# A change to a kernel

A Trainium2 kernel in Tile. Each change is traced through the code before it is run; then its result is given, and at the end why.

## The inputs

From the reference program:

~~~python
kernel_name = 'mk_xattn_ffn_d2_seqx_r4_1a9d7b'
~~~

The reference program's inputs, by name, type and shape:

~~~text
x: float32 [4, 512, 512]
ctx_1024: float32 [4, 512, 256]
L0_xattn_in_proj_w: float32 [512, 256]
L0_xattn_conv_w: float32 [512, 4]
L0_xattn_conv_b: float32 [512]
L0_xattn_x_proj_w: float32 [48, 512]
L0_xattn_dt_proj_w: float32 [512, 16]
L0_xattn_dt_proj_b: float32 [512]
L0_xattn_A_log: float32 [512, 16]
L0_xattn_D: float32 [512]
L0_ffn_gate_weight: float32 [64, 512]
L0_ffn_gate_up_proj: float32 [64, 384, 512]
L0_ffn_down_proj: float32 [64, 512, 192]
L0_ffn_similarity: float32 [64, 64]
L1_xattn_Wq: float32 [512, 2048]
L1_xattn_Wk: float32 [256, 2048]
L1_xattn_Wv: float32 [256, 2048]
L1_xattn_Wo: float32 [2048, 512]
L1_xattn_gq: float32 [128]
L1_xattn_gk: float32 [128]
L1_ffn_w1: float32 [2048, 512]
L1_ffn_w2: float32 [512, 2048]
~~~

## The kernel

This version passes the check below. Parts that the changes do not touch are left out, as marked.

~~~python
from contextlib import ExitStack
import concourse.bass as bass
import concourse.tile as tile
from concourse import mybir
from concourse._compat import with_exitstack
from concourse.masks import make_identity
F32 = mybir.dt.float32
F16 = mybir.dt.float16
BF16 = mybir.dt.bfloat16
F8 = mybir.dt.float8e4
I16 = mybir.dt.int16
I32 = mybir.dt.int32
# ... lines 13 to 16 left out
PSUM = bass.MemoryType.PSUM
DRAM = bass.MemoryType.DRAM
P = 128
B, S, DM = 4, 512, 512
NT = B * S // P
NC = DM // P
CTX = 256
# ... lines 24 to 26 left out
E, TOPK, SEL, FI = 64, 8, 4, 192
THRESH = 0.5
FL = FI - P
ROOMS = ((352, 2), (328, 4), (312, 8), (300, 12), (292, 16), (284, 24), (276, 30), (268, 36),
         (264, 40), (256, 46), (248, 54), (240, 58), (232, E))
THREE = 40
FIRST = 3
LESS = [(m - less, end) for (m, end), less in zip(ROOMS, [m for m, _ in ROOMS[1:]] + [0])]
ROOM = [next(m for m, end in ROOMS if i < end) for i in range(E)]
BASE = [2 * i + min(i, THREE) for i in range(E + 1)]
ROWS = [sum(ROOM[:i]) for i in range(E + 1)]
NB = BASE[E]
# ... lines 39 to 45 stand in the diff
class Common:
    def __init__(self, tc, pool):
        nc = tc.nc
        self.tc, self.nc, self.pool = tc, nc, pool
        self.ident = pool.tile([P, P], F32, name="ident")
        make_identity(nc, self.ident)
        self.ones = pool.tile([P, P], F32, name="ones")
        nc.vector.memset(self.ones, 1.0)
        self.half = pool.tile([P, 1], F32, name="mhalf")
        nc.vector.memset(self.half, -0.5)
    def gains(self, w):
        nc, pool = self.nc, self.pool
        g = pool.tile([HD, 2], F32, name="gains")
        nc.gpsimd.dma_start(g[:, 0:1], w["gq"])
        nc.gpsimd.dma_start(g[:, 1:2], w["gk"])
        self.gkq = pool.tile([HD, 1], F32, name="gkq")
        nc.gpsimd.tensor_tensor(self.gkq, g[:, 0:1], g[:, 1:2], ALU.mult)
        nc.gpsimd.tensor_scalar(self.gkq, self.gkq, HD ** -0.5, None, ALU.mult)
def rsqrt(nc, pool, out, v, tag):
    shape = list(out.shape)
    r = pool.tile(shape, F32, name=f"rs_r_{tag}", tag=f"rs_r_{tag}")
    t = pool.tile(shape, F32, name=f"rs_t_{tag}", tag=f"rs_t_{tag}")
# ... lines 68 to 73 left out
def layernorm_stats(nc, pool, xs, tag):
    n = len(xs)
    mv = pool.tile([P, n, 2], F32, name=f"mv_{tag}", tag=f"mv_{tag}")
    for i, x in enumerate(xs):
        st = pool.tile([P, 6], F32, name=f"st_{tag}", tag=f"st_{tag}")
# ... lines 79 to 85 left out
class Plan:
    def __init__(self):
        self.steps, self.count, self.now = [], 0, 0
    def at(self, time, f, *a):
        self.steps.append((time, self.count, f, a))
        self.count += 1
    def run(self):
        while self.steps:
            step = min(self.steps, key=lambda x: x[:2])
            self.steps.remove(step)
            self.now, _, f, a = step
            f(*a)
class Stats:
    def __init__(self, cm, x_all, pool, work):
        self.cm, self.x_all, self.work = cm, x_all, work
        self.all = [pool.tile([P, 2, 4], F32, name=f"s_all{i}") for i in range(NT // 2)]
        self.rstd, self.nmr = ([t[:, :, k] for t in self.all] for k in (2, 3))
    def pair(self, i):
        nc = self.cm.nc
        mv, rstd, nmr = self.all[i], self.rstd[i], self.nmr[i]
        for t in range(2):
            st = self.work.tile([P, 6], F32, name="s_st")
            nc.vector.bn_stats(st, self.x_all[:, 2 * i + t, :])
# ... lines 109 to 114 left out
class Gate:
    W = E + SEL
    def __init__(self, cm, x_all, w, dr, const, work, rows, turned, psum, stats):
        self.cm, self.x_all, self.dr, self.stats = cm, x_all, dr, stats
        self.work, self.rows, self.turned, self.psum = work, rows, turned, psum
# ... lines 120 to 125 left out
    def norm(self, t):
        nc = self.nc
        n, i = divmod(t, 2)
        xn = self.s[t] = self.rows.tile([P, DM], F32, name="g_xn")
        nc.scalar.activation(xn, self.x_all[:, t, :], AF.Identity,
# ... lines 131 to 138 left out
    def take(self, t):
        if t % 2 == 0:
            self.s["xT"] = self.work.tile([P, NC, 2, P], F32, name="g_xT")
        self.nc.scalar.copy(self.s["xT"][:, :, t % 2, :], self.s.pop(t))
# ... lines 143 to 177 left out
def ssm_phase(ctx, cm, x_all, w, kv, router_stats):
    tc, nc = cm.tc, cm.nc
    pool = {n: ctx.enter_context(tc.tile_pool(name=f"a_p{n}", bufs=n)) for n in (1, 2, 3, 4, 5)}
    cp = ctx.enter_context(tc.tile_pool(name="a_const", bufs=1))
    small = ctx.enter_context(tc.tile_pool(name="a_small", bufs=2))
    dp = ctx.enter_context(tc.tile_pool(name="a_dram", bufs=1, space=DRAM))
    ps = ctx.enter_context(tc.tile_pool(name="a_ps", bufs=1, space=PSUM))
    py = ctx.enter_context(tc.tile_pool(name="a_py", bufs=1, space=PSUM))
    pda = ctx.enter_context(tc.tile_pool(name="a_pda", bufs=2, space=PSUM))
    KC = CTX // P
    NP = DS // 2
    SL = NC * NP
    R = 64
    def load_x(b):
        nc.sync.dma_start(x_all[:, b * NC:(b + 1) * NC, :],
                          w["x"][b * S:(b + 1) * S, :].rearrange("(c p) d -> p c d", p=P))
    st = {}
    def load_ctx(b, again=False):
        t = pool[2].tile([P, KC, S], F32, name="ctxb")
        nc.sync.dma_start(t, w["ctxT"][:, b * S:(b + 1) * S].rearrange("(k p) s -> p k s", p=P))
        if again:
            st[b]["ctx"] = t
            return
        st[b] = dict(ctx=t, u=[], gz=[], delta=[], du=[], bb=[], cb=[],
                     mv=small.tile([P, NC, 2], F32, name="mv"))
    winT = cp.tile([P, KC, DM], F32, name="winT")
    nc.sync.dma_start(winT, w["in_proj_wT"].rearrange("(k p) e -> p k e", p=P))
# ... lines 205 to 210 stand in the diff
        nc.scalar.dma_start(t, w[n])
    negA = cp.tile([P, NC, DS], F32, name="negA")
    nc.scalar.dma_start(negA, w["A_log"].rearrange("(c p) n -> p c n", p=P))
    xpT = cp.tile([P, NC, R], F32, name="xpT")
    nc.vector.memset(xpT[:, :, DR:R // 2], 0.0)
    for at, rows_ in ((slice(0, DR), slice(0, DR)), (slice(R // 2, R), slice(DR, DR + 2 * DS))):
        nc.scalar.dma_start(xpT[:, :, at],
                            w["x_proj_wT"][:, rows_].rearrange("(c p) k -> p c k", p=P))
# ... lines 219 to 227 left out
    bc_dram = dp.tile([B, R // 2, S], F32, name="bc_dram")
# ... lines 229 to 233 left out
    def project_in(b, c):
        s = st[b]
        s["pin"] = ps.tile([P, S], F32, name="pin")
        for k in range(KC):
            nc.tensor.matmul(s["pin"], winT[:, k, c * P:(c + 1) * P], s["ctx"][:, k, :],
                             start=k == 0, stop=k == KC - 1)
    def take_in(b):
        t = st[b]["xin"] = pool[2].tile([P, S + DC - 1], F32, name="xin", tag="dA")
        nc.vector.memset(t[:, 0:DC - 1], 0.0)
        nc.scalar.copy(t[:, DC - 1:], st[b]["pin"])
    def conv(b, c, j):
        s = st[b]
        if j == 0:
            s["pin"] = ps.tile([P, S], F32, name="pc", tag="pin")
        nc.tensor.matmul(s["pin"], taps[:, c, j, :], s["xin"][:, j:j + S], start=j == 0, stop=j == DC - 1)
    def take_conv(b, c):
        u = pool[5].tile([P, S], F32, name="u")
        nc.scalar.activation(u, st[b]["pin"], AF.Identity, bias=vecs["conv_b"][:, c:c + 1])
        st[b]["u"].append(u)
    def conv_0(c):
        s = st[0]
        pin = s["pin", c] = (py if c == 1 else ps).tile([P, S], F32, name="pin0",
                                                        tag=("pa", "yT", "pin", "pv")[c])
        for k in range(KC):
            nc.tensor.matmul(pin, winT[:, k, c * P:(c + 1) * P], s["ctx"][:, k, :],
                             start=k == 0, stop=k == KC - 1)
    def take_conv_0(c):
# ... lines 261 to 263 left out
        pin = s.pop(("pin", c))
        nc.scalar.copy(t[:, DC - 1:], pin)
        u = pool[5].tile([P, S], F32, name="u")
        nc.scalar.activation(u, pin, AF.Identity, bias=vecs["conv_b"][:, c:c + 1],
                             scale=vecs["conv_w"][:, c, DC - 1:])
        s["u"].append(u)
# ... lines 270 to 282 left out
    def stats(b, c):
        sts = small.tile([P, 6], F32, name="st_a")
        nc.vector.bn_stats(sts, x_all[:, b * NC + c, :])
# ... lines 286 to 295 left out
    def silu_gz(b):
        s = st[b]
        for c in range(NC):
            gz = pool[4].tile([P, S], F32, name="gz")
            nc.scalar.activation(gz, x_all[:, b * NC + c, :], AF.Silu, bias=s["nmr"][:, c:c + 1],
                                 scale=s["rstd"][:, c:c + 1])
            s["gz"].append(gz)
        tables(nc)
    def project(b):
        pd = st[b]["pd"] = ps.tile([R, S], F32, name="pd", tag="pa")
# ... lines 306 to 311 left out
    def rows(b, g):
        for name, row in (("bb", g * NG), ("cb", DS + g * NG)):
# ... lines 314 to 316 left out
            st[b][name].append(t)
    def dt(b, c):
        pdt = st[b]["pdt"] = ps.tile([P, S], F32, name="pdt", tag="pa")
        nc.tensor.matmul(pdt, dtT[:, c * P:(c + 1) * P], st[b]["xd"][0:DR + 1, :], start=True,
                         stop=True)
    def steps_a(b):
# ... lines 323 to 325 left out
        s["relu"] = pool[2].tile([P, S], F32, name="delta")
# ... lines 327 to 330 left out
        s = st[b]
        nc.scalar.activation(s["pdt"], s["e"], AF.Identity, bias=cm.ones[:, 0:1])
        s["ln"] = pool[1].tile([P, S], F32, name="ln", tag="yg")
        nc.scalar.activation(s["ln"], s["pdt"], AF.Ln)
    def steps_b(b):
        s = st[b]
        t, delta = s.pop("pdt"), s.pop("relu")
        nc.vector.scalar_tensor_tensor(t, t, 1.0, s["e"], ALU.subtract, ALU.subtract)
# ... lines 339 to 351 stand in the diff
    def load_wv(n):
        g = n // (S // P) % (H // HG)
        cols = slice(g * HG * HD, (g + 1) * HG * HD)
        wvs[n // (S // P)] = t = pool[2].tile([P, KC, HG * HD], F32, name="Wv")
        nc.sync.dma_start(t, w["Wv"][:, cols].rearrange("(k p) e -> p k e", p=P))
    def values(b, n, Wv):
        g, kc = divmod(n, S // P)
        pv = pvs[b, n] = ps.tile([P, HG * HD], F32, name="pv")
        at = slice(kc * P, (kc + 1) * P)
        for k in range(KC):
            nc.tensor.matmul(pv, st[b]["ctx"][:, k, at], Wv[:, k, :], start=k == 0,
                             stop=k == KC - 1)
    def take_values(b, n):
        g, kc = divmod(n, S // P)
        v = pool[2].tile([P, HG * HD], F32, name="v")
        nc.scalar.copy(v, pvs.pop((b, n)))
# ... lines 368 to 379 stand in the diff
            b, c, i = seq[q]
            dAs[q] = (pool[2].tile([P, 2, S], F32, name="dA") if early else
                      pda.tile([P, 2, S], F32, name="dA"))
            for j in range(2):
                n = 2 * i + j
                nc.scalar.activation(dAs[q][:, j, :], st[b]["delta"][c], AF.Exp,
                                     scale=negA[:, c, n:n + 1])
    def scan(q):
# ... lines 388 to 391 left out
        dA, dBu = dAs.pop(q), dBus.pop(q)
# ... lines 393 to 397 left out
    def turn_onto(yT, t, first, last):
        for lc in range(NC):
            nc.tensor.matmul(yT[:, lc, :], t[:, lc * P:(lc + 1) * P], cm.ident,
                             is_transpose=True, start=first and lc == 0, stop=last,
                             skip_group_check=True)
    def sums(q):
# ... lines 404 to 406 left out
        if i == 0:
            yTs[b, c] = py.tile([P, NC, P], F32, name="yT")
# ... lines 409 to 416 left out
    def gate(b, c):
        s = st[b]
        pg = ps.tile([P, NC, P], F32, name="pgz", tag="pa")
# ... lines 420 to 426 left out
    def result(b, c):
        t = pool[1].tile([P, NC, P], F32, name="yg")
        nc.vector.tensor_tensor(t, yTs.pop((b, c)), st[b]["gzT"], ALU.mult)
        xv = x_all[:, b * NC:(b + 1) * NC, c * P:(c + 1) * P]
        nc.gpsimd.tensor_tensor(xv, xv, t, ALU.add)
    def ahead(b, s):
# ... lines 433 to 436 left out
        if s == 20 and b + 1 < B:
            load_ctx(b + 1)
        if s == 20 and b + 1 == B:
# ... lines 440 to 448 left out
        if s in (26, 28, 30):
            rows(b, (s - 26) // 2)
    def ahead_ends(b, s):
        if s in (22, 28):
            decays((b - 1) * SL + s + 2, early=True)
# ... lines 454 to 464 left out
    keys = Keys(cm, w, kv, cm.k_small, lambda n: pool[1].tile([P, S], F32, name=f"k_{n}"),
                lambda shape, name: ps.tile(shape, F32, name=name, tag=banks[name]),
                lambda b: (st[b]["ctx"], 0))
    key_plan = {}
    def key_at(q, ends, f, *a):
        key_plan.setdefault((q, ends), []).append((f, a))
    def key_task(b, h, bank):
        banks.update(pk=bank, kpss="pv")
        keys.task(b, h)
    def plan_key(q, b, h, bank):
        key_at(q, True, key_task, b, h, bank)
        key_at(q + 2, False, keys.evict)
        key_at(q + 2, True, keys.squares)
        key_at(q + 3, False, keys.take)
    for b in range(B - 1):
        for j, (s, bank) in enumerate(((14, "pa"), (22, "pin"), (24, "pin"), (26, "pin"), (30, "pin"))):
# ... lines 481 to 489 stand in the diff
            f(*a)
    for c in range(NC):
        conv_0(c)
    for c in range(NC):
        take_conv_0(c)
        taps_0(c)
        make_taps(c)
        if c > 1:
            silu_0(c - 2)
    silu_0(2)
    silu_0(3)
    project(0)
    take_project(0)
    rows(0, 0)
    for c in range(NC):
# ... lines 505 to 521 stand in the diff
        if ahead_of:
            take_values(*last)
        decays(q + 1)
        key_steps(q, False)
        if b > 0 and q % SL == 1:
            rows(b, DS // NG - 1)
        if i == 2 and q > 2:
            result(*seq[q - 3][:2])
        scan(q)
        if i == 1:
# ... lines 532 to 537 stand in the diff
            take_gate(b, c)
        to = seq[q // NP * NP + NP][0:2] if q + NP < len(seq) else None
        if to is not None:
            if i == 3:
                steps_a(to[0])
                steps_ln(to[0])
            if i == 5:
                step_du(to[0])
        if b + 1 < B:
# ... lines 547 to 551 left out
        if q % 2:
            values((b + 1) % B, q % SL // 2, wvs[q // 8])
        elif q > 0 and not ahead_of:
            take_values(*last)
        last = (b + 1) % B, q % SL // 2
        sums(q - 1)
        if to is not None:
            if i == 2:
                dt(*to)
            if i == 4:
                steps_b(to[0])
        if b + 1 < B:
# ... lines 564 to 569 left out
    for q in (len(seq), len(seq) + 1):
        for ends in (False, True):
            key_steps(q, ends)
    assert not key_plan
    result(B - 1, NC - 1)
def bmid(ap, n):
    return ap.unsqueeze(1).to_broadcast([ap.shape[0], n, ap.shape[1]])
@with_exitstack
def moe_phase(ctx, cm, x_all, w, kv, dr, router_stats, out):
# ... lines 579 to 581 left out
    ssm_phase(cm, x_all, w, kv, router_stats)
    keep = ctx.enter_context(tc.tile_pool(name="b_keep", bufs=1))
    dp = ctx.enter_context(tc.tile_pool(name="b_dram", bufs=1, space=DRAM))
    y_dram = dp.tile([ROWS[E], DM], F32, name="y_dram")
    z_dram = dp.tile([NOV * P, DM], F32, name="z_dram")
    r = dict(wk=keep.tile([P, NT, TOPK], F32, name="wk"),
# ... lines 588 to 593 left out
    with ExitStack() as es:
# ... lines 595 to 597 left out
        keys = Keys(cm, w, kv, cm.k_small, None, None, None)
        with tc.tile_pool(name="e_w", bufs=4) as wp:
            ex = Experts(cm, w, dr, y_dram, r, wp)
            route(cm, x_all, w, dr, router_stats, r, more, late, keys, ex)
            ctx_k = ex.run(tern, more, late, keys, kv)
        order.close()
        many = nc.values_load(r["many"][0:1, 0:1], min_val=0, max_val=NOV)
        with tc.If(many > 0):
            rest(cm, x_all, w, dr["xn"], z_dram, r, many)
    with tc.manual_schedule():
        attend(cm, x_all, w, kv, y_dram, r["wk"], r["pos"], tern, late, ctx_k, keys.wk, out)
@with_exitstack
def combine(ctx, cm, x_all, y_dram, wk, pos):
    gp = ctx.enter_context(cm.tc.tile_pool(name="b_comb", bufs=8))
    for t in range(NT):
        for k in range(TOPK):
            combine_slot(cm, gp, x_all, y_dram, wk, pos, t, k)
def combine_slot(cm, pool, x_all, y_dram, wk, pos, t, k):
    nc = cm.nc
    yg = gather(nc, pool, "yg", DM, y_dram[:, :], pos[:, t, k:k + 1])
    nc.vector.scalar_tensor_tensor(x_all[:, t, :], yg, wk[:, t, k:k + 1], x_all[:, t, :],
                                   ALU.mult, ALU.add)
@with_exitstack
def route(ctx, cm, x_all, w, dr, router_stats, r, more, late, keys, ex):
    tc, nc = cm.tc, cm.nc
    cp = ctx.enter_context(tc.tile_pool(name="r_const", bufs=1))
    p2 = ctx.enter_context(tc.tile_pool(name="r_p2", bufs=2))
    p3 = ctx.enter_context(tc.tile_pool(name="r_p3", bufs=3))
    ps = ctx.enter_context(tc.tile_pool(name="r_ps", bufs=1, space=PSUM))
# ... lines 627 to 633 left out
    def small_psum(shape, dtype=F32):
        return ps.tile(shape, dtype, name="psmall")
    def iota(shape, name, pattern, mult=0, dtype=I32, long=False):
        t = late.tile(shape, dtype, name=name, tag="hq") if long else cp.tile(shape, dtype, name=name)
        gp.iota(t, pattern=pattern, base=0, channel_multiplier=mult)
        return t
    def cast(t, name, dtype=F32):
        f = c[name] = cp.tile(list(t.shape), dtype, name=name)
# ... lines 642 to 652 left out
    def made(name, shape, pattern, mult=0, dtype=F32):
        casts.append((iota(shape, f"{name}_i", pattern, mult, long=name == "bias"), name, dtype))
    def before():
# ... lines 656 to 658 left out
        casts.append((t, "before", F16))
# ... lines 660 to 667 left out
    router = Gate(cm, x_all, w, dr, cp, p2, p3, pt2, pl1, router_stats)
    nc.sync.dma_start(sim, w["similarity"])
    k_ctx = cp.tile([P, CTX // P, S], F32, name="k_ctx")
    left = [(1, h) for h in list(range(H // 2, H)) + list(range(5, H // 2))]
    left += [(b, h) for b in (2, 3) for h in range(5, H // 2)]
    banks = dict(pk="k", kpss="k")
    def load_keys():
        gp.dma_start(k_ctx, w["ctxT"][:, S:2 * S].rearrange("(k p) s -> p k s", p=P))
        keys.load(H // 2, H, late, "hid", gp)
        keys.load(5, H // 2, more, "slot_tmp", gp)
        load_ctx(2, more, "wt")
    ctx = {1: k_ctx}
# ... lines 680 to 683 left out
    def key_row(n):
# ... lines 685 to 689 left out
        kTs.append(kTs.pop(0))
        return kTs[-1]
    keys.row = key_row
    keys.psum = lambda shape, name: pl1.tile(shape, F32, name=name, tag=banks[name])
    keys.ctx = lambda b: (ctx[b], 0)
    def some_key(pk="k", kpss="g_plT"):
        banks.update(pk=pk, kpss=kpss)
        keys.task(*left.pop(0))
# ... lines 698 to 704 left out
    def count(t):
# ... lines 706 to 710 left out
        if i == 0:
            c["mT", h] = ps.tile([E, HALF, P], F16, name=f"pm{h}", tag=f"big{h}")
# ... lines 713 to 751 left out
    def remap(h):
        pm = ps.tile([P, HALF, E], F32, name=f"pc{h}", tag=f"big{h}")
# ... lines 754 to 757 left out
    def add_half():
        with nc.allow_low_precision("whole numbers up to 8"):
            vec.tensor_reduce(half_sum, chosen[:, 0:HALF, :].rearrange("p t e -> p e t"), AX.X, ALU.add)
    def ranks(h):
        pr = c["rank", h] = ps.tile([P, HALF, E], F32, name=f"pr{h}", tag=f"big{h}")
# ... lines 763 to 777 left out
        at = slice(h * HALF, (h + 1) * HALF)
# ... lines 779 to 784 left out
    def decode(h):
        at = slice(h * HALF, (h + 1) * HALF)
        v = p2.tile([P, HALF, TOPK], I32, name="v")
        vec.tensor_scalar(v, top[:, at, :], -1.0, None, ALU.add)
        for out, op, by in ((col, ALU.arith_shift_right, 7), (lin, ALU.bitwise_and, P - 1)):
            t = p2.tile([P, HALF, TOPK], I32, name="v2")
            vec.tensor_scalar(t, v, by, None, op)
# ... lines 792 to 828 left out
        c["at"] = cp.tile([E, E], F16, name="at")
        vec.tensor_scalar(c["at"], c["e"][0:E, :], place, None, ALU.is_equal)
    def weight_rows():
        pp = small_psum([P, E])
        pe.matmul(pp, c["lanes"], c["at"], start=True, stop=True)
        rows = cp.tile([P, E], F32, name="rows")
        vec.tensor_scalar(rows, pp, float(P), c["lane"], ALU.mult, ALU.add)
        vec.tensor_copy(r["widx"], rows)
    def to_places():
        ls = cp.tile([P, 3, E], F16, name="ls")
        act.copy(ls, c["list"].rearrange("p (a e) -> p a e", a=3))
        pl = ps.tile([E, 3, P], F16, name="plT", tag="big0")
# ... lines 841 to 844 left out
        pk = ps.tile([P, 3, E], F32, name="ptok", tag="big1")
        for a in range(3):
            pe.matmul(pk[:, a, :], lT[:, a, :], c["at"], start=True, stop=True)
        vec.tensor_copy(r["tok"], pk)
# ... lines 849 to 872 left out
    for t in range(2):
        ahead("take", t)
        ahead("norm", t + 2)
    for t in range(0, NT, 2):
        ahead("turn", t + 2)
        keys.squares()
        router.logits(t + 1)
        keys.take()
        ahead("take", t + 2)
# ... lines 882 to 884 left out
        ahead("take", t + 3)
        router.exps(t + 1)
        ahead("norm", t + 5)
        if 2 <= t <= 14:
            some_key(kpss="k")
            keys.evict()
# ... lines 891 to 900 left out
    keys.squares()
    keys.take()
    counts(NT - 2)
    assert not casts
    def key_ends():
        keys.squares()
        keys.take()
    def two_keys():
        some_key("g_pl")
        key_ends()
        keys.evict()
    T = 0
    plan.at(T + 0.6, some_key)
    plan.at(T + 0.6, keys.evict)
    plan.at(T + 0.7, mapping)
    plan.at(T + 0.8, two_keys)
    plan.at(T + 4.8, key_ends)
# ... lines 918 to 926 left out
    plan.at(U - 0.3, keys.evict)
    plan.at(U - 0.2, two_keys)
    plan.at(U + 0.1, key_ends)
    for t in (4, 7, 10, 13):
        plan.at(U + 1.8 * t + 3.1, some_key)
        plan.at(U + 1.8 * t + 3.1, keys.evict)
        plan.at(U + 1.8 * (t + 1) + 3.1, key_ends)
# ... lines 934 to 941 left out
    for f in (some_key, keys.evict, two_keys, key_ends):
# ... lines 943 to 945 left out
class Keys:
    KC = CTX // P
    KB = S // P
    def __init__(self, cm, w, kv, small, row, psum, ctx, direct=None):
        self.cm, self.nc, self.w, self.kv = cm, cm.nc, w, kv
        self.small, self.row, self.psum, self.ctx, self.direct = small, row, psum, ctx, direct
        self.wk = {}
        self.pk = self.sq = self.pss = None
    def load(self, h0, h1, pool, tag, queue=None):
        t = pool.tile([P, self.KC, (h1 - h0) * HD], F32, name="k_w", tag=tag)
        for h in range(h0, h1, HG):
            cols = slice(h * HD, min(h + HG, h1) * HD)
            (queue or self.nc.sync).dma_start(t[:, :, cols.start - h0 * HD:cols.stop - h0 * HD],
                                   self.w["Wk"][:, cols].rearrange("(k p) e -> p k e", p=P))
        for h in range(h0, h1):
            self.wk[h] = t[:, :, (h - h0) * HD:(h - h0 + 1) * HD]
    def task(self, b, h):
        ctx, at = self.ctx(b)
        pk = self.psum([HD, S], "pk")
        for k in range(self.KC):
            self.nc.tensor.matmul(pk, self.wk[h][:, k, :], ctx[:, k, at:at + S], start=k == 0,
                                  stop=k == self.KC - 1)
        self.pk = b, h, pk
    def evict(self):
        if self.pk is None:
            return
        b, h, pk = self.pk
        sq, kT = self.row("sq"), self.row("kT")
        self.nc.scalar.activation(sq, pk, AF.Square)
        self.nc.scalar.activation(kT, pk, AF.Copy, scale=self.cm.gkq)
        self.nc.sync.dma_start(self.kv["k"][b, h], kT)
        self.pk, self.sq = None, (b * H + h, sq)
    def squares(self):
        if self.sq is None:
            return
        i, sq = self.sq
        pss = self.psum([P, self.KB], "kpss")
        for j in range(self.KB):
            self.nc.tensor.matmul(pss[:, j:j + 1], sq[:, j * P:(j + 1) * P], self.cm.ones[:, 0:1],
                                  start=True, stop=True)
        self.sq, self.pss = None, (i, pss)
    def take(self):
        if self.pss is None:
            return
        i, pss = self.pss
        if self.direct is None:
            ms = self.small.tile([P, self.KB], F32, name="k_ms")
        else:
            ms, self.direct = self.direct[:, 0:self.KB], self.direct[:, self.KB:]
        self.nc.scalar.activation(ms, pss, AF.Copy, bias=EPS, scale=1.0 / HD)
        if self.direct is None:
            self.nc.sync.dma_start(self.kv["ms"][:, i * self.KB:(i + 1) * self.KB], ms)
        self.pss = None
# ... lines 999 to 1004 left out
class Expert:
    def __init__(self, cm, wp, sp, yp, ps, pg, po, w, xn_dram):
        self.cm, self.nc = cm, cm.nc
        self.wp, self.sp, self.yp, self.ps, self.pg, self.po = wp, sp, yp, ps, pg, po
# ... lines 1009 to 1050 left out
        at = slice(2 * P, 2 * P + n)
# ... lines 1052 to 1073 left out
    def down(self, s, outs):
        nc, n, h, wd, W = self.nc, s["n"], s["h"], s["wd"], DM // 2
        rows = [slice(j * P, j * P + m) for j, m in enumerate(n)]
# ... lines 1077 to 1104 left out
class Experts:
    def __init__(self, cm, w, dr, y_dram, r, wp):
        self.cm, self.w, self.dr, self.y_dram, self.r, self.wp = cm, w, dr, y_dram, r, wp
        self.st = [{} for _ in range(E)]
# ... lines 1109 to 1124 left out
    def run_in(self, ctx, tern, more, late, keys, kv):
        cm, ex, st = self.cm, self.ex, self.st
        tc = cm.tc
        ex.sp = ctx.enter_context(tc.tile_pool(name="e_s", bufs=2))
        ex.yp = ctx.enter_context(tc.tile_pool(name="e_y", bufs=3))
        ex.ps = ctx.enter_context(tc.tile_pool(name="e_ps", bufs=2, space=PSUM))
        ex.pg = ctx.enter_context(tc.tile_pool(name="e_pg", bufs=3, space=PSUM))
        ex.po = ctx.enter_context(tc.tile_pool(name="e_po", bufs=3, space=PSUM))
        ex.tp = ctx.enter_context(tc.tile_pool(name="e_xt", bufs=1))
# ... lines 1134 to 1143 left out
        for i in range(E + 2):
# ... lines 1145 to 1155 left out
            if i >= 2:
                ends = list(range(ROWS[i - 2], ROWS[i - 1], P)) + [ROWS[i - 1]]
# ... lines 1158 to 1166 left out
    ctx = {}
    for b, tag in ((2, "Th"), (3, "hq")):
        ctx[b] = late.tile([P, CTX // P, S], F32, name="k_ctx", tag=tag)
# ... lines 1170 to 1172 left out
def slot_tasks(cm, dr, kv, r, pool, ps):
# ... lines 1174 to 1181 left out
    def rooms():
# ... lines 1183 to 1193 left out
        first = c["first"] = pool.tile([E, 1], F32, name="s_first")
# ... lines 1195 to 1231 left out
        at = slice(q * NC, (q + 1) * NC)
# ... lines 1233 to 1249 left out
            vec.tensor_tensor(codes, codes, bmid(c["first"], NT), ALU.add)
# ... lines 1251 to 1262 left out
            vec.tensor_reduce(r["wk"][:, :, k:k + 1], tmp, AX.X, ALU.add)
# ... lines 1264 to 1266 left out
        vec.tensor_tensor(r["wk"], r["wk"], f, ALU.mult)
        vec.tensor_scalar(f, top, -1.0, 0.0, ALU.add, ALU.max)
        vec.tensor_copy(r["pos"], f)
    KB = S // P
# ... lines 1271 to 1278 left out
    def key_norms(step):
# ... lines 1280 to 1288 left out
        else:
# ... lines 1290 to 1292 left out
            rows = pool.tile([P, P], F32, name="krows")
# ... lines 1294 to 1308 left out
def rest(ctx, cm, x_all, w, xn_dram, z_dram, r, many):
    tc, nc = cm.tc, cm.nc
    vec, gp = nc.vector, nc.gpsimd
    cp = ctx.enter_context(tc.tile_pool(name="o_const", bufs=1))
    p2 = ctx.enter_context(tc.tile_pool(name="o_p2", bufs=2))
    shape = [P, NT, TOPK]
    def iota(shape, name, pattern, mult=0, dtype=F32):
# ... lines 1316 to 1328 left out
    with tc.tile_pool(name="o_ps", bufs=1, space=PSUM) as ps:
        ends = []
# ... lines 1331 to 1385 left out
        for name, op, by in (("blk", ALU.arith_shift_right, 7), ("lin", ALU.bitwise_and, P - 1)):
            ti = cp.tile(shape, I32, name=f"o_{name}_i")
            vec.tensor_scalar(ti, rowi, by, None, op)
            f = cp.tile(shape, F32, name=f"o_{name}")
            vec.tensor_copy(f, ti)
            parts.append(f)
        ptok = ps.tile([P, NOV], F32, name="o_ptok")
# ... lines 1393 to 1403 left out
        vec.tensor_scalar(done, iota_b[0:E, :], ends[1], None, ALU.is_ge)
        pe = ps.tile([P, NOV], F32, name="o_pe")
        nc.tensor.matmul(pe, cm.ones[0:E, :], done, start=True, stop=True)
        rows = cp.tile([P, NOV], F32, name="o_rows")
        vec.tensor_scalar(rows, pe, float(E - 1), None, ALU.min)
        vec.tensor_scalar(rows, rows, float(P), lane, ALU.mult, ALU.add)
        vec.tensor_copy(widx, rows)
# ... lines 1411 to 1415 left out
    ps = ctx.enter_context(tc.tile_pool(name="o_eps", bufs=1, space=PSUM))
    pg = ctx.enter_context(tc.tile_pool(name="o_pg", bufs=3, space=PSUM))
    ex = Expert(cm, wp, wp, wp, ps, pg, ps, w, xn_dram)
    with tc.For_i(0, many, 1) as i:
        at = wp.tile([P, 2], I32, name="o_at")
# ... lines 1421 to 1427 left out
    combine(cm, x_all, z_dram, wo, pos)
class Ternary:
    def __init__(self, cm, keep, w):
        self.cm, self.w = cm, w
# ... lines 1432 to 1436 left out
    def tasks(self, pool, ps):
        cm, nc = self.cm, self.cm.nc
# ... lines 1439 to 1450 left out
        loads = [(n, c) for n in range(2) for _ in range(2) for c in range(2 * NC)]
        ready = []
        def fetch():
            if loads:
                ready.append(load(*loads.pop(0)))
# ... lines 1456 to 1459 left out
        def mean(n):
            one = pool.tile([P, 1], F32, name="wone")
            nc.vector.tensor_reduce(one, self.part[n], AX.X, ALU.add)
            def left():
                pm = ps.tile([P, 1], F32, name="pm", tag="pt")
# ... lines 1465 to 1485 left out
def attend(ctx, cm, x_all, w, kv, y_dram, wk, pos, tern, late, ctx_k, wk_k, out):
# ... lines 1487 to 1493 left out
    W4 = HG * HD
    KB = S // P
    NG4 = H // HG
    half = pool[1].tile([P, HG], F32, name="half")
    nc.vector.memset(half, -0.5)
    groups = [(b, g) for b in range(B) for g in range(NG4)]
    heads = [(b, g, h) for b, g in groups for h in range(HG)]
    xnTs, st = {}, {}
    ks, vs, eTs, oTs, es = {}, {}, {}, {}, {}
    rows = [(t, k) for t in range(NT) for k in range(TOPK)]
    ygs = []
    def fetch(n, into=None):
        for _ in range(n):
            t, k = rows.pop(0)
# ... lines 1508 to 1511 left out
            ygs.append((yg, t, k))
    def add(n):
        for _ in range(n):
            yg, t, k = ygs.pop(0)
            nc.vector.scalar_tensor_tensor(x_all[:, t, :], yg, wk[:, t, k:k + 1], x_all[:, t, :],
                                           ALU.mult, ALU.add)
    def stats(t, name):
        sts = small.tile([P, 6], F32, name=f"st_{name}")
        nc.vector.bn_stats(sts, x_all[:, t, :])
# ... lines 1521 to 1526 left out
        st[name, t] = mv, rstd
    def normed(t, name):
        mv, rstd = st.pop((name, t))
        xn = st[name, t] = pool[1].tile([P, DM], F32, name=f"xn_{name}")
        nc.vector.tensor_scalar(xn, x_all[:, t, :], mv[:, 0:1], rstd, ALU.subtract, ALU.mult)
# ... lines 1532 to 1547 left out
    def load_o(b, g, h0=0, h1=HG):
        s = st[b, g]
        if h0 == 0:
            s["Wo"] = pool[2].tile([P, HG, DM], F32, name="Wo")
# ... lines 1552 to 1554 left out
    def load_kv(n):
        if n < len(heads):
            b, g, h = heads[n]
            kT = pool[3].tile([HD, S], F32, name="kT")
            nc.sync.dma_start(kT, kv["k"][b, g * HG + h])
            rk = pool[2].tile([HD, S], F32, name="rk")
            first = (b * H + g * HG + h) * KB
            r = kv["r"][first:first + KB, :].rearrange("n p -> (n p)")
            nc.sync.dma_start(rk, r.unsqueeze(0).to_broadcast([HD, S]))
            vs[n] = pool[4].tile([P, KB, HD], F32, name="v")
            nc.sync.dma_start(vs[n], kv["v"][b, g, :, :, h * HD:(h + 1) * HD])
            ks[n] = kT, rk
    def norm_k(n, by=nc.gpsimd):
        if n < len(heads):
            kT, rk = ks[n]
            by.tensor_tensor(kT, kT, rk, ALU.mult)
            ks[n] = kT
    def queries(b, g, i):
        s = st[b, g]
        pq = pmm.tile([P, HG, HD], F32, name="pq", tag="pmm")
# ... lines 1575 to 1577 left out
        sq = pool[1].tile([P, HG, HD], F32, name="sq")
        nc.scalar.activation(sq, pq, AF.Square)
        s["q"] = pq, sq
    def norm_q(b, g):
        pq, sq = st[b, g]["q"]
        ms = small.tile([P, HG], F32, name="qms")
        nc.vector.tensor_reduce(ms, sq, AX.X, ALU.add)
        rq = small.tile([P, HG], F32, name="rq")
        nc.gpsimd.tensor_scalar(ms, ms, 1.0 / HD, EPS, ALU.mult, ALU.add)
        nc.gpsimd.tensor_tensor(rq, ms, half, ALU.pow)
        st[b, g]["q"] = pq, rq
    def scale_q(b, g):
        pq, rq = st[b, g]["q"]
        qn = st[b, g]["q"] = pool[1].tile([P, HG, HD], F32, name="qn")
        nc.vector.tensor_tensor(qn, pq, rq.unsqueeze(2).to_broadcast([P, HG, HD]), ALU.mult)
    def turn_q(b, g, i):
        s = st[b, g]
        if i == 0:
            s["qT"] = pool[2].tile([HD, HG, S], F32, name="qT")
        qn = s.pop("q")
        pt = ptr.tile([P, HG, P], F32, name="pqt", tag="pt")
        for h in range(HG):
# ... lines 1600 to 1617 left out
    def by_dma(n, i):
        if not HG <= n < len(heads) - 1:
            return False
        return i < (3 if n < len(heads) - HG else 2)
    def split(n, i):
        e, _ = es.pop((n, i))
# ... lines 1624 to 1634 left out
        at = slice(i * P, (i + 1) * P)
# ... lines 1636 to 1644 left out
    def join_q(b, g, i):
        s = st[b, g]
        if i == 0:
            s["qT"] = pool[2].tile([HD, HG, S], F32, name="qT")
        join_planes(s["qT"][:, :, :], turned.pop((b, g, "q", i)), i)
    def turn(n, i):
        if n not in eTs:
            eTs[n] = pool[1].tile([P, KB, S], F32, name="eT")
        e, _ = es.pop((n, i))
# ... lines 1654 to 1657 left out
    def values(n):
        po = pav.tile([HD, S], F32, name="po")
# ... lines 1660 to 1662 left out
        oTs[n] = pool[7].tile([HD, S], F32, name="oT")
        nc.scalar.copy(oTs[n], po)
    def project(j, i, pool=pmm, tag="pmm"):
        b, g = groups[j]
        px = pool.tile([P, DM], F32, name="px", tag=tag)
        for h in range(HG):
            nc.tensor.matmul(px, oTs[j * HG + h][:, i * P:(i + 1) * P], st[b, g]["Wo"][:, h, :],
                             start=h == 0, stop=h == HG - 1)
        st["px", i] = px
    def take_projected(j, i):
        xv = x_all[:, groups[j][0] * NC + i, :]
        nc.vector.tensor_tensor(xv, xv, st.pop(("px", i)), ALU.add)
    NH = DH // P
    CH = 512
# ... lines 1677 to 1739 left out
        at = slice(n * CH, (n + 1) * CH)
# ... lines 1741 to 1753 left out
    def ffn_y(t):
        *_, de = ff.pop(t)
        po = ff.pop(("po", t))
        y = ff[t] = pool[1].tile([P, DM], F32, name="y", tag="sq" if t >= NT - NC else "y")
        nc.vector.scalar_tensor_tensor(y, po, de, x_all[:, t, :], ALU.mult, ALU.add)
# ... lines 1759 to 1761 left out
    def put(where, u, f, *a):
        where.setdefault(u, []).append((f, *a))
    last = len(groups) - 1
    for n, (b, g, h) in enumerate(heads):
        j = n // HG
        u = n * KB
        if j < last and j > 0:
# ... lines 1769 to 1772 left out
            if h < HG - 1:
# ... lines 1774 to 1777 left out
        if j < last and j > 0 and h == HG - 1:
# ... lines 1779 to 1786 left out
        at = n % H
        if b + 1 < B:
# ... lines 1789 to 1799 left out
        if b > 0 and h == 1:
# ... lines 1801 to 1807 left out
            for k, at in enumerate((8, 9, 12, 12)):
# ... lines 1809 to 1821 left out
    n_ms = len(KEYS_LATE) * KB
    ms = pool[1].tile([P, n_ms], F32, name="k_ms")
    def key_row(n):
        if n == "sq":
            return pool[2].tile([P, S], F32, name="k_sq", tag="planes")
        return pool[7].tile([P, S], F32, name=f"k_{n}", tag="oT")
    def key_bank(shape, name):
        if name == "kpss":
            return pav.tile(shape, F32, name=name, tag="po")
        return psc.tile(shape, F32, name=name, tag="psc")
# ... lines 1832 to 1843 stand in the diff
    for n in range(NC * TOPK):
        at = n % 16 - KB
        if n >= 16 and 0 <= at < KB:
            at = -1
        later(START + n * GAP, fetch, 1, places[at] if at >= 0 else None)
        later(START + n * GAP + FLIGHT, add, 1)
    left = list(KEYS_LATE)
    def key_task():
        keys.task(*left.pop(0))
        keys.evict()
    def key_ends():
        keys.squares()
        keys.take()
    def some_keys():
        keys.task(*left.pop(0))
        keys.squares()
        keys.evict()
        keys.take()
    for i in range(H // 2):
        later(2.6 * i, some_keys)
    later(FRONT + 0.4, key_ends)
    for i in range(NC):
        end = START + ((i + 1) * TOPK - 1) * GAP + FLIGHT
        later(end + 0.1, stats, i, "c")
        later(end + 2.3, normed, i, "c")
        at = FRONT + i * WINDOW
        later(at, turn_x, i)
        later(at + 0.5, key_task)
        later(at + 2.2, queries, 0, 0, i)
        later(at + 5.6, key_ends)
        later(at + 6.4, norm_q, 0, 0)
# ... lines 1875 to 1885 stand in the diff
        if i < KB - 2:
            later(at + 15, turn, 0, i)
    for f, n, time in ((load_q, 0, 9.5), (load_kv, 0, 14.5), (load_q, 1, 17.5), (load_kv, 1, 44),
                       (load_kv, 2, 50)):
        later(time, f, n)
    for n in range(3):
        later(FRONT + (0, 2.5, 3.2)[n] * WINDOW + 9, norm_k, n, nc.vector)
    def last_norms():
        rsqrt(nc, small, ms, ms, "late")
    def last_keys():
        pr = ptr.tile([n_ms, P], F32, name="pkr", tag="pt")
        nc.tensor.transpose(pr, ms, cm.ident)
# ... lines 1898 to 1906 stand in the diff
    load_q(2)
    load_o(0, 0)
    load_kv(3)
    put(back, KB * 3 + 4, last_norms)
    put(back, KB * 5 + 4, last_keys)
    for u in range(KB, len(heads) * KB + 2):
        n, i = divmod(u, KB)
        if n < len(heads):
# ... lines 1915 to 1917 left out
        before, landed = divmod(u - 2, KB), divmod(u - 3, KB)
        behind = i == 1 and n < len(heads) - HG
# ... lines 1920 to 1940 left out
    t0 = (B - 1) * NC
    def first(i):
# ... lines 1943 to 1947 left out
    def inner(i):
# ... lines 1949 to 1953 left out
        for k in (0, 2, 1, 3):
            part, to = (x[:, k * CH:(k + 1) * CH] for x in (hid, hq))
            if k == 2:
                nc.gpsimd.tensor_scalar(part, part, sc, MAGIC, ALU.mult, ALU.add)
                nc.gpsimd.tensor_scalar(to, part, -MAGIC, 1.0, ALU.add, ALU.mult)
            else:
                nc.vector.tensor_scalar(part, part, sc, MAGIC, ALU.mult, ALU.add)
                if k == 0:
                    nc.gpsimd.tensor_scalar(to, part, -MAGIC, 1.0, ALU.add, ALU.mult)
                else:
                    nc.scalar.activation(to, part, AF.Copy, bias=-MAGIC)
    def rows_out(i):
        t = t0 + i
        *_, de = ff.pop(t)
# ... lines 1968 to 1970 left out
        nc.gpsimd.tensor_tensor(y, y, x_all[:, t, :], ALU.add)
# ... lines 1972 to 1974 left out
    first(0)
    rows_in(0)
    ffn_xT(t0)
    first(1)
    first(2)
# ... lines 1980 to 1989 left out
    first(3)
# ... lines 1991 to 2012 left out
def whole(ctx, tc, io):
    nc = tc.nc
    keep = ctx.enter_context(tc.tile_pool(name="keep", bufs=1))
    x_all = keep.tile([P, NT, DM], F32, name="x_all")
    cm = Common(tc, keep)
    dp = ctx.enter_context(tc.tile_pool(name="kv", bufs=1, space=DRAM))
    kv = dict(v=dp.tile([B, H // HG, P, S // P, HG * HD], F32, name="v_dram"),
              k=dp.tile([B, H, HD, S], F32, name="k_dram"),
              ms=dp.tile([P, B * H * (S // P)], F32, name="ms_dram"),
              r=dp.tile([B * H * (S // P), P], F32, name="r_dram"))
    dr = dict(xn=dp.tile([B * S, DM], F32, name="xn_dram"),
              z=dp.tile([NT, P, 3, Gate.W], F32, name="z_dram"))
    cm.k_small = ctx.enter_context(tc.tile_pool(name="k_small", bufs=2))
    stats = Stats(cm, x_all, keep, cm.k_small)
    moe_phase(cm, x_all, io, kv, dr, stats, io["out"])
def kernel(**inputs):
# ... lines 2029 to 2031 left out
    def get(name):
        return np.asarray(inputs[name])
# ... lines 2034 to 2038 left out
    arrays = {
        "x": get("x").reshape(B * S, DM),
        "ctxT": get("ctx_1024").reshape(B * S, CTX).T,
# ... lines 2042 to 2057 left out
        "Wk": get(c + "Wk"),
        "Wv": get(c + "Wv"),
        "Wo": get(c + "Wo"),
        "gq": get(c + "gq").reshape(HD, 1),
        "gk": get(c + "gk").reshape(HD, 1),
# ... lines 2063 to 2067 left out
    io = {n: nc.dram_tensor(n, v.shape, mybir.dt.from_np(v.dtype), kind="ExternalInput").ap()
          for n, v in arrays.items()}
    io["out"] = nc.dram_tensor("out", (B * S, DM), F32, kind="ExternalOutput").ap()
# ... lines 2071 to 2073 left out
    return r.results[0]["out"].reshape(B, S, DM)
~~~

## The check

Each version is built for the chip and then run in the instruction-level simulator with its race detector on. The run must end, and the outputs must be finite and agree with the reference within bounds. A version can fail by a data race, a semaphore race, a deadlock, NaN or inf, wrong values, a read of memory that it has not written, or a refusal by the build. The simulator fills memory that was never written with NaN and refuses most reads of bytes that still belong to an earlier tile. Tile gives a tile its slot at its first write; tiles of one tag take their slots in the order in which the code first writes them, while other ready work may be reordered; a deadlock over slots is found when the kernel is built. The race detector takes semaphore waits and drains, with what follows from them, as order. Queue order serves between TensorE's matmuls and transposes, except in the row-tile case below; on another engine it does not order a compute instruction's write after an earlier compute instruction's read, whatever the distance. It also counts as data races, when nothing orders them, two engines on one PSUM bank and 32-partition quadrant, reads included; two matmuls from different row tiles of one tiling mode into one bank and quadrant; and two Pool instructions in which different Q7 cores both read or both write the same 16 partitions, the cores being counted from each operand's start partition. A wait on an engine's compute instruction covers its earlier compute instructions. Most reads of SBUF or PSUM bytes last written under another tensor's name are refused, padding included.

## Change 1, to the kernel above

~~~diff
--- before.py
+++ after.py
@@ -39,7 +39,8 @@
 NOV = (B * S * TOPK - (ROOM[-1] - P + 1)) // P
 H, HD = 16, 128
 HG = 4
-KEYS_LATE = [(b, h) for b in (2, 3) for h in range(8, H)]
+EARLY = 3
+KEYS_LATE = [(b, h) for b in (2, 3) for h in range(8, H - EARLY * (b == 3))]
 DH = 2048
 RESET = 1e30
 MAGIC = 12582912.0
@@ -205,6 +206,9 @@
     load_ctx(0)
     load_x(0)
     load_ctx(1)
+    wk_first = pool[2].tile([P, KC, EARLY * HD], F32, name="k_w", tag="Wv",
+                            padded_shape=[P, KC, HG * HD])
+    nc.sync.dma_start(wk_first, w["Wk"][:, 0:EARLY * HD].rearrange("(k p) e -> p k e", p=P))
     vecs = {}
     for n, shape in (("conv_w", [P, NC, DC]), ("conv_b", [P, NC]), ("D", [P, NC])):
         t = vecs[n] = cp.tile(shape, F32, name=f"v_{n}")
@@ -339,13 +343,13 @@
         nc.vector.tensor_tensor(t, s["ln"], t, ALU.subtract)
         nc.vector.tensor_tensor(delta, delta, t, ALU.add)
         s["delta"].append(delta)
-    def step_du(b):
+    def step_du(b, by=nc.gpsimd):
         s = st[b]
         c = len(s["du"])
         delta = s["delta"][c]
         du = pool[2].tile([P, S], F32, name="du")
-        nc.gpsimd.tensor_tensor(du, delta, s["u"][c], ALU.mult)
-        nc.gpsimd.memset(delta[:, 0:1], RESET)
+        by.tensor_tensor(du, delta, s["u"][c], ALU.mult)
+        by.memset(delta[:, 0:1], RESET)
         s["du"].append(du)
     VT = H // HG * (S // P)
     pvs, wvs = {}, {}
@@ -368,12 +372,12 @@
         nc.sync.dma_start(kv["v"][b, g, :, kc, :], v)
     seq = [(b, c, i) for b in range(B) for c in range(NC) for i in range(NP)]
     dBus, dAs, hcs, yTs = {}, {}, {}, {}
-    def inputs(q):
+    def inputs(q, by=nc.gpsimd):
         if q < len(seq):
             b, c, i = seq[q]
             j = i % 2 * 2
             dBus[q] = pool[3].tile([P, 2, S], F32, name="dBu")
-            nc.gpsimd.tensor_tensor(dBus[q], st[b]["bb"][i // 2][:, j:j + 2, :],
+            by.tensor_tensor(dBus[q], st[b]["bb"][i // 2][:, j:j + 2, :],
                                     st[b]["du"][c].unsqueeze(1).to_broadcast([P, 2, S]), ALU.mult)
     def decays(q, early=False):
         if q < len(seq) and q not in dAs:
@@ -481,9 +485,10 @@
             key_at(b * SL + s - 3, False, keys.load, j, j + 1, pool[2], "k_w")
             plan_key(b * SL + s, b + 1, j, bank)
     last_q = (B - 1) * SL
-    for h in range(H):
-        plan_key(last_q + 2 * h, 0, h, "pin")
-    for h, q in ((0, last_q - 8), (HG, last_q + 6), (2 * HG, last_q + 8), (3 * HG, last_q + 16)):
+    ends = [(0, h) for h in range(EARLY, H)] + [(B - 1, h) for h in range(H - EARLY, H)]
+    for i, (b, h) in enumerate(ends):
+        plan_key(last_q + 2 * i, b, h, "pin")
+    for h, q in ((0, last_q - 8), (HG, last_q), (2 * HG, last_q + 2), (3 * HG, last_q + 10)):
         key_at(q, True, keys.load, h, h + HG, pool[2], "dA")
     def key_steps(q, ends):
         for f, a in key_plan.pop((q, ends), ()):
@@ -505,17 +510,38 @@
         stats(0, c)
     norm(0)
     dt(0, 0)
+    firsts = []
+    for h in range(EARLY):
+        at = iter((NT - 2 * h - 2, NT - 2 * h - 1))
+        k = Keys(cm, w, kv, cm.k_small, lambda n, at=at: x_all[:, next(at), :],
+                 lambda shape, name, h=h: (py if name == "pk" and h == 1 else ps).tile(
+                     shape, F32, name=name,
+                     tag="pv" if name == "kpss" else "yT" if h == 1 else "pin"),
+                 lambda b: (st[b]["ctx"], 0))
+        k.wk[h] = wk_first[:, :, h * HD:(h + 1) * HD]
+        firsts.append(k)
+    for h in range(2):
+        firsts[h].task(0, h)
     steps_a(0)
     steps_ln(0)
-    steps_b(0)
-    step_du(0)
-    decays(0)
-    decays(1)
-    inputs(0)
-    inputs(1)
     load_wv(0)
     for g in range(1, DS // NG):
         rows(0, g)
+    firsts[0].evict()
+    firsts[0].squares()
+    firsts[2].task(0, 2)
+    firsts[1].evict()
+    firsts[0].take()
+    firsts[1].squares()
+    steps_b(0)
+    step_du(0, nc.vector)
+    decays(0)
+    firsts[2].evict()
+    firsts[1].take()
+    firsts[2].squares()
+    decays(1)
+    inputs(0, nc.vector)
+    inputs(1)
     for q, (b, c, i) in enumerate(seq):
         inputs(q + 2)
         ahead_of = b + 1 < B and q % 2 == 0 and q > 0
@@ -532,6 +558,7 @@
             direct(b, c)
         if q == 0:
             silu_gz(0)
+            firsts[-1].take()
         if q % SL == 8 and b + 1 < B:
             load_x(b + 1)
         if i == 2:
@@ -1832,12 +1859,11 @@
     keys = Keys(cm, w, kv, small, key_row, key_bank,
                 lambda b: (ctx_k[b], 0), direct=ms)
     keys.wk = wk_k
-    first = KEYS_LATE[0][1]
     steps = []
     def later(time, f, *a):
         steps.append((time, len(steps), f, a))
     START, GAP, FLIGHT = 3.0, 1.35, 6.0
-    FRONT, WINDOW = 21.0, 14.5
+    FRONT, WINDOW = 21.0, 12.0
     wide = [pool[1].tile([P, KB, S], F32, name="yg_first", tag="eT")]
     wide += [pool[2].tile([P, HG, DM], F32, name="yg_more", tag="Wo") for _ in range(2)]
     places = [t[:, k] for t in wide for k in range(KB)]
@@ -1875,11 +1901,12 @@
         later(at + 6.5, queries, 0, 1, i)
         later(at + 8.5, scale_q, 0, 0)
         later(at + 10, turn_q, 0, 0, i)
-        later(at + 10.4, key_task)
+        if i < NC - EARLY:
+            later(at + 10.4, key_task)
         later(at + 10.8, norm_q, 0, 1)
         later(at + 12.1, scores, 0, i)
         later(at + 12.9, scale_q, 0, 1)
-        later(at + 13, key_ends)
+        later(at + 12.2, key_ends)
         later(at + 14, turn_q, 0, 1, i)
         if i < KB - 1:
             later(at + 14.7, weights, 0, i)
@@ -1898,9 +1925,10 @@
         rows = pool[1].tile([n_ms, P], F32, name="k_rows", tag="xn_d")
         nc.scalar.copy(rows, pr)
         for b in (2, 3):
-            at = (b * H + first) * KB
-            nc.sync.dma_start(kv["r"][at:at + n_ms // 2, :],
-                              rows[(b - 2) * n_ms // 2:(b - 1) * n_ms // 2, :])
+            at = [i for i, (c, _) in enumerate(KEYS_LATE) if c == b]
+            to = (b * H + KEYS_LATE[at[0]][1]) * KB
+            nc.sync.dma_start(kv["r"][to:to + len(at) * KB, :],
+                              rows[at[0] * KB:(at[-1] + 1) * KB, :])
     for *_, f, a in sorted(steps, key=lambda x: x[:2]):
         f(*a)
     assert not left
~~~

### Trace

1. Hunks in order.
- Constants: `EARLY = 3`; `KEYS_LATE` drops (3, 13..15) and goes from 16 to 13 entries.
- `wk_first`: new tile in `pool[2]`, tag "Wv", shape [128, 2, 384] padded to [128, 2, 512], loaded on `nc.sync`.
- `step_du` and `inputs` gain an engine argument.
- Key plan of the last sequence: (0, 3..15), then (3, 13..15); `keys.load` times move to `last_q`, +2, +10 (tag "dA").
- Prologue: three `Keys` objects; rows are `x_all` tiles; PSUM tags "pin", "yT", "pv"; `load_wv(0)` and `rows` move ahead of `steps_b(0)`.
- `firsts[-1].take()` at q == 0.
- `attend`: `first` removed, `WINDOW` 14.5 to 12.0, second `key_task` only for i < 1, `key_ends` at +12.2.
- `last_keys`: new ranges into `kv["r"]`.

2. Constants. `sums(q - 1)`, the test `i == 5` and `s in (22, 28)` fit NP = 8, SL = 32; `values` uses `q % SL // 2` up to 15 = VT − 1, which agrees. So `last_q` = 96 and `len(seq)` = 128. NT = 16, NC = 4, KB = 4.

3. Coverage of keys. Batch 0: heads 0..2 by `firsts`, 3..15 by `ends`. Batch 3: heads 0..4 by the loop over `range(B - 1)`, 5..7 in `route`, 8..12 late, 13..15 by `ends`. Each is computed once. `ends` has 16 entries, tasks at q = 96..126, last `take` at 129, inside `(len(seq), len(seq) + 1)`; `assert not key_plan` holds. Do the batch-3 tasks find `st[3]["ctx"]`? They run at q = 122, 124, 126. "ctxb" has two slots: ctx 3 is written at q = 84, and ctx 0 is reloaded (`again`) under `s == 20 and b + 1 == B`, whose body is left out. Batch-0 tasks start at q = 96, so both tiles are live in the last sequence in two slots, and no later load is printed. `st[3]["ctx"]` is intact.

4. Weight loads in "dA" (two slots). Head h of batch 0 runs at q = 96 + 2(h − 3). Group 0 (loaded q = 88) serves head 3 at 96. Group 1 (loaded 96) serves 98..104. Group 2 (loaded 98) takes group 0's slot, whose last read is at 96: free. It serves 106..112. Group 3 (loaded 106) takes group 1's slot, last read at 104; head 12 first reads it at 114, and (3, 15) last at 126. At q = 96 the task was registered before the load, and reads `wk[3]` from group 0. The early decays in "dA" occur at s = 22, 28 of sequences with `b + 1 < B`, unchanged, as is the load at 88. No third live tile, no stale weight.

5. `wk_first` in tag "Wv". Slots: `wk_first` first, `wvs[0]` second, `wvs[1]` waits for the release of `wk_first`, whose last reader is `firsts[2].task(0, 2)` in the prologue. That task needs "pin" freed by `firsts[0].evict()`, which precedes it in code. The reads cover columns 0..383, all written by the DMA; the padding is never read. The padded size equals a Wv tile, so SBUF does not grow.

6. `x_all` as scratch. `evict` calls `self.row("sq"), self.row("kT")`: h = 0 gets tiles 14, 15; h = 1 gets 12, 13; h = 2 gets 10, 11. Each is [128, 512], matching `pk` [HD, S]. Are they live data? Tiles 8..11 are loaded by `load_x(2)` at q = 40, tiles 12..15 by `load_x(3)` at q = 72. Until then nothing printed reads them. The scratch writes, the DMA to `kv["k"]` and the `squares` matmuls are accesses on the tile `x_all`, so Tile orders the later load after those reads by semaphore. Reads of the scratch follow its write under the same name. Closed by `load_x(b + 1)` overwriting all four tiles.

7. PSUM slots, by hand. `dt(0, 0)` holds "pa". Task 0 takes "pin"; task 1 takes "yT" in `py` (both last used by `conv_0`, freed in `take_conv_0`). "pv": `firsts[0].squares` writes, `firsts[0].take` reads, then `firsts[1].squares`, `firsts[1].take`, `firsts[2].squares`, and `take` at q = 0. The next "pv" user is `values` at q = 1; `take_values(*last)` needs q > 0. The first loop "yT" comes in `sums`, after `firsts[1].evict()`. "pin" is freed by `firsts[2].evict()`. ScalarE order: evict 0, evict 1, take 0, decays(0), evict 2, take 1; TensorE order: task 0, task 1, squares 0, task 2, squares 1, squares 2. Every wait points backwards in code, so no slot cycle forms. No new PSUM tag is created. The four single-column matmuls each carry `start=True`; the Trainium skill, "PSUM — Partial Sum Buffer", states that this clears bits and not data, so earlier columns survive.

8. "k_ms" (two slots): three tiles, each written by ScalarE and sent out by DMA; the third waits only on the first DMA. `gkq` is read earlier than before; the call of `gains` is left out, and Tile orders the read after a traced write.

9. Moved `load_wv(0)` and `rows(0, g)`. They are DMAs that depend on `bc_dram`, written before `rows(0, 0)`. Their count before the loop is unchanged and none waited on `steps_b`. The body of `rows` is left out.

10. VectorE variants. `tensor_tensor(du, delta, u)`, `memset(delta[:, 0:1], RESET)` and the broadcast multiply have SBUF operands from partition 0, legal on VectorE. The memset writes a column the previous VectorE instruction reads; queue order does not cover that, but both are traced on tile `delta`, and Tile records the write-after-read dependence and emits the semaphore. `decays(0)` reads after the memset, as required.

11. Late keys. Tasks: 8 `some_keys` + 4 at `at + 0.5` + 1 = 13 = `len(KEYS_LATE)`; `assert not left` holds. Times: `some_keys` 0..18.2, `key_ends` 21.4, then task 21.5 / ends 26.6, task 31.4 / ends 33.2, task 33.5 / ends 38.6, task 45.5 / ends 50.6, task 57.5 / ends 62.6. The move to +12.2 puts 33.2 before 33.5, so no `sq` is overwritten; extra `key_ends` return on None. Takes occur in list order into `direct`, 52 columns, all written before `rsqrt`.

12. Shrunk window against single-slot tiles. `turn_x(i+1)` at +12; `queries(0, 0, i+1)` overwrites `st[0,0]["q"]` at +14.2, after its pop at +10. Group 1: `qn` written +12.9, read +14, next `qn` at +20.5; `sq` written +14.2 after `norm_q(0, 1)` at +10.8. `normed(i, "c")` falls at 20.75, 31.55, 42.35, 53.15, before `turn_x` at 21, 33, 45, 57, and each after the previous `turn_x`. `norm_k` times: 30, 60, 68.4, after `load_kv` at 14.5, 44, 50. `scores(0, 0)` at 33.1 follows `norm_k(0)`. `scores(0, i+1)` at +24.1 follows `weights` and `turn` at +14.7, +15. `load_q(1)` at 17.5 precedes 27.5. The bodies of `scores`, `weights`, `turn_x` are left out.

13. `last_keys`. b = 2: `at` 0..7, `to` = 160, rows 0:32 into 160:192. b = 3: `at` 8..12, `to` = 224, rows 32:52 into 224:244. Rows 244:256 must come from `key_norms`, with `ms` columns now written in the first phase. Its body is left out, and the diff leaves it alone; whether it follows `KEYS_LATE` is not printed.

14. Forecast. No fault follows from the printed lines: counts, slot orders and time order all close. The riskiest new access is the scratch use of `x_all` tiles 10..15, closed by `load_x(b + 1)` at q = 40 and 72 under Tile's tracking. Residual risk lies in rows 244:256 of `kv["r"]` and in the tighter window. The version is expected to pass.

Verdict before the run: it passes the check (chance of passing: 71 in 100).

### Result

The version passed the check. It also gave the right result on a Trainium2 chip.

## Why change 1 passed

A near version read memory that it had not written, or went out of bounds:

~~~text
RuntimeError: Attempt to read data for sbuf tensor k_ms_12464 (id: 2221) accessed memory that's potentially conflicting with
  - tok_4241 (line 623, id: 738)
~~~

From that version to this one:

~~~diff
--- before.py
+++ after.py
@@ -1907,5 +1907,5 @@
         later(at + 12.1, scores, 0, i)
         later(at + 12.9, scale_q, 0, 1)
-        later(at + 13, key_ends)
+        later(at + 12.2, key_ends)
         later(at + 14, turn_q, 0, 1, i)
         if i < KB - 1:
~~~

The weakest place is the order of `key_task` and `key_ends` in `attend` once `WINDOW` is 12.0. The rule comes from the code. `Keys` holds one pending `self.sq`. `evict` overwrites it, and only `squares` followed by `take` fills the next KB = 4 columns of `ms`. Each `key_task` therefore needs a `key_ends` before the next `key_task`, so that 13 takes fill all `n_ms` = 52 columns.

For i = 0 the second task runs at 21 + 10.4 = 31.4, and the first task of i = 1 at 33 + 0.5 = 33.5. `later(at + 12.2, key_ends)` falls at 33.2, between the two.

In the near version `later(at + 13, key_ends)` falls at 34. The task at 33.5 replaces the `sq` of key (3, 9) before it is consumed. Only 12 takes happen and columns 48 to 51 are never written. `rsqrt(nc, small, ms, ms, "late")` reads the whole tile, which is likely the refused read of `k_ms_12464` over bytes last held by `tok_4241`. The message names the tiles, not the instruction.

The original kernel had the same `at + 13`. There `WINDOW` = 14.5 protected it, putting the next task at 36. The near version on a chip: not run.

The trace in hindsight. Step 11 decided it: 33.2 precedes 33.5, so 13 takes fill 52 columns. Step 14 nonetheless ranked the `x_all` scratch as the riskiest access.

Step 3 is false in "ctx 3 is written at q = 84". `values((b + 1) % B, ...)` already reads `st[3]["ctx"]` at q = 65, so the load at s = 20 falls at q = 52, and q = 84 is likely the reload of ctx 0. The step's conclusion stands. Step 9 is false in saying that both moved calls depend on `bc_dram`: `load_wv(0)` reads `w["Wv"]`. Its conclusion stands too.

Steps 2, 3, 8, 9, 12 and 13 rested on left-out lines. The simulator pass and the chip run settle both open doubts: rows 244:256 of `kv["r"]` and the tighter window.

To carry over. When a change shortens the period of a time-sorted plan such as `WINDOW`, recompute the absolute times across neighbouring trips. Check that every step which overwrites a single pending value (`self.sq`) comes after its consumer, then count the writes against the width of the tile that is read whole.
